# A change to a kernel

A Trainium2 kernel in raw Bass. Each change is traced through the code before it is run; then its result is given, and at the end why.

## The inputs

From the reference program:

~~~python
kernel_name = 'mk_flamingo_gated_d1_seqx_r4_635fb9'
~~~

The reference program's inputs, by name, type and shape:

~~~text
x: float32 [32, 128, 512]
ctx_512: float32 [32, 128, 128]
g_xattn: float32 [1]
g_ffn: float32 [1]
L0_xattn_Wq: float32 [2048, 512]
L0_xattn_w_kc_q: float32 [16, 128, 384]
L0_xattn_w_kc_kv: float32 [16, 128, 128]
L0_xattn_W_qr: float32 [16, 384, 64]
L0_xattn_W_kr: float32 [16, 128, 64]
L0_xattn_Wo: float32 [512, 2048]
L0_ffn_router: float32 [512, 8]
L0_ffn_w_up_gate: float32 [8, 512, 704]
L0_ffn_w_down: float32 [8, 352, 512]
L0_ffn_shared_w_up_gate: float32 [512, 2816]
L0_ffn_shared_w_down: float32 [1408, 512]
~~~

## The kernel

This version passes the check below. Parts that the changes do not touch are left out, as marked.

~~~python
from contextlib import ExitStack
import concourse.bass as bass
from concourse import mybir
F32 = mybir.dt.float32
BF16 = mybir.dt.bfloat16
I32 = mybir.dt.int32
ALU = mybir.AluOpType
ACT = mybir.ActivationFunctionType
AX = mybir.AxisListType
P = 128
NB = 32
S = 128
D = 512
KT = D // P
H = 16
R = 64
DQ = 384
NPAIR = H // 2
UPB = 4
NU = NB * UPB
NG = NB // 2
EPS = 1e-5
RSQRT_SEED = float(0x5F3759DF)
RSQRT_OPS = 17
E = 8
I = 352
CAP = 1280
J = 1408
JT = J // P
SLICE = KT * 2 * P + D
PIECE = SLICE // 2
IT = 3
IW = [P, P, I - 2 * P]
XW = KT * 2 * I + IT * D
XPIECE = XW // 4
TPX = CAP // P
NQ = E * TPX // 2
HI, LO = 0, 1
PASSES = ((HI, HI), (HI, LO), (LO, HI))
FIRST_STEP, LOOP_STEP, LOOPS, LAST_STEP = -24, 16, 5, 135
FFN_FIRST = 98
BODY = 16
def build(nc, x, kv_t, kv_n, gates, Wq, w_qk, W_qr, W_kr, w_kv, Wo_t, router, tables, ident, w_shared, w_expert,
          route_const, token_ids, out):
    ctx = ExitStack()
    with ctx:
        def sem(name):
            return ctx.enter_context(nc.semaphore(name))
        def bank(name):
            return ctx.enter_context(nc.psum_tensor(name, [P, 512], F32))
        ARENA = 52900
        arena = ctx.enter_context(nc.sbuf_tensor("arena", [P, ARENA], F32))
        taken = [0]
        def words(n):
            at = taken[0]
            taken[0] += n
            assert taken[0] <= ARENA, taken[0]
            return arena[:, at:at + n]
        def halves(region):
            return region.bitcast(BF16)
        ident_sb = words(P)
        table_sb = words(4 * P)
        router_sb = words(KT * E)
        gate_sb = words(2)
        tanh_sb = words(2)
        route_sb = words(2 * P + E)
        token_sb = words(NB).bitcast(I32)
        one, waited = words(1), words(16)
        zero_ids = words(E * CAP // P).bitcast(I32)
        logits = words(NB * E).rearrange("p (b e) -> p b e", e=E)
        slot_of = words(2 * NB).bitcast(I32).rearrange("p (b c) -> p b c", c=2)
        scatter_to = words(2 * NB).bitcast(I32).rearrange("p (b c) -> p b c", c=2)
        weight_of = words(2 * NB).rearrange("p (b c) -> p b c", c=2)
        bm_at = taken[0]
        B_region = words(2 * KT * H * R // 2)
        B_w = halves(B_region).rearrange("p (l t n) -> p l t n", l=2, t=KT)
        M_region = words(2 * H * D // 2)
        M_w = halves(M_region).rearrange("p (l h n) -> p l h n", l=2, h=H)
        BM_region = arena[:, bm_at:taken[0]]
        k_region = words(2 * NPAIR * 512)
        work_at = taken[0]
        Kr_w = halves(words(H * R)).rearrange("p (l n) -> p l n", l=2)
        q_region = words(2 * NPAIR * 256)
        qT = [halves(q_region[:, g * 2048:(g + 1) * 2048]).rearrange("p (l m n) -> p l m n", l=2, m=NPAIR)
              for g in range(2)]
        kblk = [halves(k_region[:, g * 4096:(g + 1) * 4096]).rearrange("p (l m b n) -> p l m b n", l=2, m=NPAIR, b=2)
                for g in range(2)]
        xT1_region = words(2 * KT * 256)
        xT1 = [halves(xT1_region[:, g * 1024:(g + 1) * 1024]).rearrange("p (l t n) -> p l t n", l=2, t=KT)
               for g in range(2)]
        kvT_region = words(2 * 256)
        kvT = [halves(kvT_region[:, g * 256:(g + 1) * 256]).rearrange("p (l n) -> p l n", l=2) for g in range(2)]
        kvN_region = words(2 * 256)
        kvN = [halves(kvN_region[:, g * 256:(g + 1) * 256]).rearrange("p (l b n) -> p l b n", l=2, b=2)
               for g in range(2)]
        kvT_raw = words(512).rearrange("p (r n) -> p r n", r=2)
        kvN_raw = words(256).rearrange("p (b n) -> p b n", b=2)
        rope_a = words(256)
        rope_b = words(256)
        prob_region = words(4 * 512)
        prob = prob_region.rearrange("p (u h n) -> p u h n", u=4, h=4)
        kr_at = taken[0]
        pT_region = words(512)
        pT = halves(pT_region).rearrange("p (l n) -> p l n", l=2)
        cT_region = words(512)
        cT = halves(cT_region).rearrange("p (l h n) -> p l h n", l=2, h=4)
        neg_max = words(16).rearrange("p (u h) -> p u h", u=4)
        den = words(16).rearrange("p (u h) -> p u h", u=4)
        rden = words(16).rearrange("p (u h) -> p u h", u=4)
        x_ln = words(2 * D).rearrange("p (b n) -> p b n", b=2)
        xn1 = words(2 * D).rearrange("p (b n) -> p b n", b=2)
        x1 = words(2 * D).rearrange("p (b n) -> p b n", b=2)
        factor_at = taken[0]
        xn2 = words(2 * D).rearrange("p (b n) -> p b n", b=2)
        xT32 = words(2 * D).rearrange("p (b n) -> p b n", b=2)
        xT2 = [halves(words(D)).rearrange("p (l t n) -> p l t n", l=2, t=KT) for _ in range(2)]
        stats = words(4 * 6).rearrange("p (c n) -> p c n", c=4)
        mean = words(4)
        mean_dif = words(4)
        var_eps = words(4)
        shifted = words(4)
        rstd = words(4)
        newton = words(4)
        work_region = arena[:, work_at:taken[0]]
        stage = words(2 * H * (D // 2 + 32))
        wqk_sb = stage[:, 0:3 * H * P].rearrange("p (t h k) -> p t h k", t=3, h=H)
        wqr_sb = stage[:, 3 * H * P:3 * H * (P + R)].rearrange("p (t h r) -> p t h r", t=3, h=H)
        Wq_sb = M_region.rearrange("p (h d) -> p h d", h=H)
        A_w = halves(prob_region[:, 0:H * R]).rearrange("p (l h r) -> p l h r", l=2, h=H)
        Wq_w = [halves(r).rearrange("p (l h d) -> p l h d", l=2, h=H // 2) for r in (k_region[:, 4096:], stage[:, 0:4096])]
        assert pT_region.shape == cT_region.shape
        kr_stage = arena[:, kr_at:kr_at + H * R]
        wo_wkv = words(4 * (D + P))
        mf_ring = wo_wkv.rearrange("p (s n) -> p s n", s=4)
        assert factor_at + 4 * (D + P) <= taken[0]
        mf_w = halves(arena[:, factor_at:factor_at + 4 * (D + P)]).rearrange("p (s l n) -> p s l n", s=4, l=2)
        wsh_raw = wo_wkv[:, 0:3 * PIECE].rearrange("p (s n) -> p s n", s=3)
        wsh = [halves(stage[:, i * SLICE:(i + 1) * SLICE]).rearrange("p (l n) -> p l n", l=2) for i in range(6)]
        wsh += [halves(k_region[:, i * SLICE:(i + 1) * SLICE]).rearrange("p (l n) -> p l n", l=2) for i in range(5)]
        wx = [halves(BM_region[:, i * XW:(i + 1) * XW]).rearrange("p (l n) -> p l n", l=2) for i in range(2)]
        spare = [BM_region[:, 2 * XW:], work_region]
        used = [0, 0]
        def reuse(n, r=1):
            at = used[r]
            used[r] += n
            assert used[r] <= spare[r].shape[1], (used, spare[r].shape)
            return spare[r][:, at:at + n]
# ... lines 148 to 172 left out
        score_bank = [bank("score0"), bank("score1")]
        t_bank = bank("t_bank")
        c_bank = bank("c_bank")
# ... lines 176 to 179 left out
        def piece_bank(q):
            return score_bank[1] if q % 2 == 1 and q < 8 else p_bank
# ... lines 182 to 187 left out
        x1_d = nc.dram_tensor("x1_d", [NB, S, D], F32, kind="Internal").ap()
        xn2_d = nc.dram_tensor("xn2_d", [NB, S, D], F32, kind="Internal").ap()
        xT2_d = nc.dram_tensor("xT2_d", [NB, P, 2 * D], BF16, kind="Internal").ap()
        y_d = nc.dram_tensor("y_d", [8, S, D], F32, kind="Internal").ap()
        slot_token_d = nc.dram_tensor("slot_token_d", [E * CAP, 1], I32, kind="Internal").ap()
        xrow_d = nc.dram_tensor("xrow_d", [E * CAP, D], F32, kind="Internal").ap()
# ... lines 194 to 200 left out
        wq_hi, wq_lo = sem("wq_hi"), [sem("wq_lo_even"), sem("wq_lo_odd")]
        mf_hi, mf_lo = sem("mf_hi"), sem("mf_lo")
        m_mm, m_hi, m_lo = sem("m_mm"), sem("m_hi"), sem("m_lo")
        tanh_done, kblk_zero = sem("tanh_done"), sem("kblk_zero")
        xln_in, kvt_in, kvn_in = sem("xln_in"), sem("kvt_in"), sem("kvn_in")
        xres_in = [sem("xres_in0"), sem("xres_in1")]
        x1_out = [sem("x1_out0"), sem("x1_out1")]
        xn2_out = [sem("xn2_out0"), sem("xn2_out1")]
        xT2_out = [sem("xT2_out0"), sem("xT2_out1")]
        scored, maxed, exped, inverted, normed = (sem("scored"), sem("maxed"), sem("exped"), sem("inverted"),
                                                  sem("normed"))
        pt_mm, pt_hi, pt_lo = sem("pt_mm"), sem("pt_hi"), sem("pt_lo")
        ct_mm, ct_hi, ct_lo = sem("ct_mm"), sem("ct_hi"), sem("ct_lo")
        o_mm, x1_done = sem("o_mm"), sem("x1_done")
        pr_mm, pr_hi, pr_lo = sem("pr_mm"), sem("pr_hi"), sem("pr_lo")
        ln_mm = {"l1": sem("l1_mm"), "l2": sem("l2_mm")}
        ln_up = {"l1": sem("l1_up"), "l2": sem("l2_up")}
        ln_lo = {"l1": sem("l1_lo"), "l2": sem("l2_lo")}
        lg_mm, lg_up = sem("lg_mm"), sem("lg_up")
        stat1, stat2 = sem("stat1"), sem("stat2")
        rsqrt_step, xn1_ready, xn2_ready = sem("rsqrt_step"), sem("xn1_ready"), sem("xn2_ready")
# ... lines 222 to 230 left out
        zeroed, ids_zero, scattered = sem("zeroed"), sem("ids_zero"), sem("scattered")
# ... lines 232 to 241 left out
        def wait(eng, s, c, per, it):
            if it is None:
                if c > 0:
                    eng.wait_ge(s, c)
            else:
                assert c > 0
                eng.wait_ge(s, it * per + c)
        def at(c, per, it):
            return c if it is None else it * per + c
        def run_steps(eng, step, last=LAST_STEP):
            for k in range(-12, LOOP_STEP):
                step(k, None)
            with eng.Fori(0, LOOPS) as it:
                for k in range(LOOP_STEP, LOOP_STEP + BODY):
                    step(k, it)
            for k in range(LOOP_STEP + BODY * LOOPS, last + 1):
                step(k, None)
        def within(i, n):
            return 0 <= i < n
        def run_shared(eng, step):
            for v in range(22, 33):
                step(v, None)
            with eng.Fori(0, 2) as it:
                for v in range(33, 55):
                    step(v, it)
            for v in range(77, 89):
                step(v, None)
        def run_experts(eng, step, first=-1):
            for k in range(first, 3):
                step(k, None)
            with eng.Fori(0, 3) as it:
                for k in range(3, 13):
                    step(k, it)
            for k in range(33, NQ + 1):
                step(k, None)
        def attention_over(eng):
            for s, c in ((o_mm, NB), (x1_done, NB), (lg_mm, NB), (lg_up, NB), (xn2_ready, NB), (ln_lo["l2"], NB),
                         (ropeN_step, 6 * NG)):
                eng.wait_ge(s, c)
            for p in range(2):
                for s in (x1_out, xn2_out, xT2_out):
                    eng.wait_ge(s[p], 16 * NB // 2)
        @block.sync
        def _(sp):
            def step(k, it):
                m = k % 8
                if m == 1:
                    g = (k + 23) // 8
                    if within(g, NG):
                        wait(sp, ropeT_step, 5 * g, 10, it)
                        sp.dma_start(kvT_raw, kv_t[at(g, 2, it)]).then_inc(kvt_in, 16)
                if m == 5:
                    g = (k + 11) // 8
                    if within(g, NG):
                        wait(sp, ropeN_step, 6 * g, 12, it)
                        sp.dma_start(kvN_raw, kv_n[at(g, 2, it)]).then_inc(kvn_in, 16)
                if k % 4 == 0 and within(k // 4 - 1, NB):
                    b = k // 4 - 1
                    wait(sp, x1_done, b + 1, 4, it)
                    sp.dma_start(x1_d[at(b, 4, it)], x1[:, b % 2, :]).then_inc(x1_out[b % 2], 16)
                if m == 2:
                    g = (k + 22) // 8
                    if within(g, NG):
                        wait(sp, xn1_ready, 2 * g, 4, it)
                        sp.dma_start(x_ln, x_g[at(g, 2, it)]).then_inc(xln_in, 16)
                    g = k // 8 - 1
                    for b in (2 * g, 2 * g + 1):
                        if within(b, NB):
                            wait(sp, xn2_ready, b + 1, 4, it)
                            sp.dma_start(xn2_d[at(b, 4, it)], xn2[:, b % 2, :]).then_inc(xn2_out[b % 2], 16)
                    for b in (2 * g + 2, 2 * g + 3):
                        if within(b, NB):
                            wait(sp, x1_out[b % 2], 16 * (b // 2), 32, it)
                            wait(sp, xn2_ready, b - 1, 4, it)
                            sp.dma_start(x1[:, b % 2, :], x[at(b, 4, it)]).then_inc(xres_in[b % 2], 16)
                if m in (6, 7):
                    b = 2 * (k // 8 - 1) + m - 6
                    if within(b, NB):
                        wait(sp, ln_lo["l2"], b + 1, 4, it)
                        sp.dma_start(xT2_d[at(b, 4, it)],
                                     xT2[b % 2].rearrange("p l t n -> p (l t n)")).then_inc(xT2_out[b % 2], 16)
                if -12 <= k < -8:
                    load_m(2 * (k + 12) + 8)
                    load_m(2 * (k + 12) + 9)
                if it is None and within(k - FFN_FIRST + 1, 12):
                    load_wsh(k - FFN_FIRST + 1)
            x_g = x.rearrange("(g b) s d -> g s b d", b=2)
            wo_h = Wo_t.rearrange("(h k) n -> h k n", h=H)
            def load_m(h):
                wait(sp, mf_lo, h - 3, 0, None)
                sp.dma_start(mf_ring[:, h % 4, 0:D], wo_h[h]).then_inc(wo_in[h % 4], 16)
                sp.dma_start(mf_ring[:, h % 4, D:], w_kv[h]).then_inc(wo_in[h % 4], 16)
            def load_wsh(n):
                sp.wait_ge(m_mm, H)
                wait(sp, wsh_lo, n - 2, 0, None)
                sp.dma_start(wsh_raw[:, n % 3, :], w_shared[n // 2, :, (n % 2) * PIECE:(n % 2 + 1) * PIECE])\
                    .then_inc(wsh_in[n % 3], 16)
            def load_wx(n, it):
                wait(sp, wx_lo, n - 1, 8, it)
                sp.dma_start(wx_raw[:, n % 2, :], w_x[at(n // 4, 2, it), n % 4]).then_inc(wx_in[n % 2], 16)
# ... lines 342 to 344 left out
            def load_a(c):
                heads = slice(4 * c, 4 * c + 4)
                sp.dma_start(wqk_sb[:, :, heads, :].rearrange("p t h k -> p t (h k)"), w_qk4[c]).then_inc(wa_in[c], 16)
                sp.dma_start(wqr_sb[:, :, heads, :].rearrange("p t h r -> p t (h r)"), W_qr4[c]).then_inc(wa_in[c], 16)
# ... lines 349 to 351 left out
            step(-23, None)
            sp.dma_start(ident_sb, ident).then_inc(table_in, 16)
            sp.dma_start(table_sb, tables).then_inc(table_in, 16)
            load_a(2)
# ... lines 356 to 370 left out
            sp.wait_ge(zeroed, 2)
            sp.dma_start(slot_token_d.rearrange("(p c) o -> p (c o)", p=P), zero_ids).then_inc(ids_zero, 16)
            xT2_g = xT2_d.rearrange("(g b) p n -> g p b n", b=4)
            for h in range(4, 8):
                load_m(h)
            run_steps(sp, step, NU - 2)
            sp.wait_ge(scored, NU)
            sp.dma_start(xs[0], xT2_g[0]).then_inc(xs_in[0], 16)
            for k in range(NU - 1, LAST_STEP + 1):
# ... lines 380 to 396 left out
            def load_ids(e, it):
                wait(sp, xt_mm, 5 * (e - 1), 10, it)
                sp.dma_start(ids[:, e % 2, :], ids_e[at(e, 2, it)]).then_inc(ids_in[e % 2], 16)
# ... lines 400 to 441 left out
            def store_out(t, c, it):
                wait(sp, comb_2, c + 1, 8, it)
                sp.dma_start(out[at(t, 8, it)], y_sb[:, t % 4, :]).then_inc(y_out, 16)
# ... lines 445 to 450 left out
        def _(pe):
            def step(k, it):
# ... lines 453 to 463 left out
                        for a, w in PASSES:
                            mm = pe.matmul(o_bank[b % 2][:, :], lhsT=cT[:, a, h, :], rhs=M_w[:, w, 4 * hg + h, :],
                                           start=(hg == 0 and n == 0), stop=(hg == 3 and n == 11))
                            n += 1
                    if hg == 3:
                        mm.then_inc(o_mm, 1)
                u = k + 1
                if within(u, NU):
                    g, b = u // 8, u // 4
                    wait(pe, pt_lo, u + 1, 16, it)
                    wait(pe, ct_lo, u, 16, it)
                    if u % 8 == 0:
                        wait(pe, ropeN_step, 6 * (g + 1), 12, it)
                    for n, (a, w) in enumerate(PASSES):
                        mm = pe.matmul(c_bank[:, :], lhsT=kvN[g % 2][:, a, b % 2, :], rhs=pT[:, w, :],
                                       start=(n == 0), stop=(n == 2))
                    mm.then_inc(ct_mm, 1)
                u = k + 2
                if within(u, NU):
                    wait(pe, normed, u + 1, 16, it)
                    wait(pe, pt_lo, u, 16, it)
                    for h in range(4):
                        mm = pe.transpose(t_bank[:, h * S:(h + 1) * S], prob[:, u % 4, h, :], ident_sb)
                    mm.then_inc(pt_mm, 1)
                u = k + 4
                if within(u, NU):
                    g, b, hg = u // 8, u // 4, u % 4
                    wait(pe, exped, u - 1, 16, it)
                    wait(pe, pr_lo, 8 * g + 2 * hg + 2, 16, it)
                    for pr in range(2):
                        mp = 2 * hg + pr
                        for n, (a, w) in enumerate(PASSES):
                            mm = pe.matmul(score_bank[u % 2][:, pr * 256:(pr + 1) * 256],
                                           lhsT=qT[g % 2][:, a, mp, (b % 2) * S:(b % 2 + 1) * S],
                                           rhs=kblk[g % 2][:, w, mp, b % 2, :], start=(n == 0), stop=(n == 2))
                    mm.then_inc(scored, 1)
                q = k + 12
                if within(q, 8 * NG):
# ... lines 502 to 529 left out
            def misc_free(t1, b, bl, it):
                for s, c, top in ((ln_lo["l1"], t1, NB), (ln_up["l2"], b, NB), (lg_up, bl, NB)):
                    wait(pe, s, min(c, top) if it is None else c, 4, it)
            def misc(k, it):
                m = k % 8
# ... lines 535 to 556 left out
            def ln_transposes(rows, done):
                for t in range(KT):
                    mm = pe.transpose(m_bank[:, t * P:(t + 1) * P], rows[:, t * P:(t + 1) * P], ident_sb)
                mm.then_inc(done, 1)
            def fuse_m(h):
                pe.wait_ge(mf_lo, h + 1)
                if h < 2:
                    pe.wait_ge(b_lo, 5 + h)
                else:
                    pe.wait_ge(m_lo, h - 1)
                for n, (a, w) in enumerate(PASSES):
                    mm = pe.matmul(o_bank[h % 2][:, :], lhsT=mf_w[:, h % 4, a, D:], rhs=mf_w[:, h % 4, w, 0:D],
                                   start=(n == 0), stop=(n == 2))
                mm.then_inc(m_mm, 1)
# ... lines 571 to 708 left out
            def shared_step(v, it):
                if 22 < v < 88:
                    gate_up(v, it)
                if v > 22:
                    down(v - 1, it)
            run_shared(pe, shared_step)
        @block.scalar
        def _(act):
            def step(k, it):
                m = k % 8
                u = k + 1
                if within(u, NU):
                    wait(act, ct_mm, u + 1, 16, it)
                    act.copy(cT[:, HI].rearrange("p h n -> p (h n)"), c_bank[:, :]).then_inc(ct_hi, 1)
                u = k + 2
                if within(u, NU):
                    wait(act, pt_mm, u + 1, 16, it)
                    act.copy(pT[:, HI, :], t_bank[:, :]).then_inc(pt_hi, 1)
                if k % 2 == 1:
                    upper_piece(k + 12, it)
                u = k + 4
                if within(u, NU):
                    wait(act, maxed, u + 1, 16, it)
                    for h in range(4):
                        mm = act.activation(prob[:, u % 4, h, :], score_bank[u % 2][:, h * S:(h + 1) * S], ACT.Exp,
                                            bias=neg_max[:, u % 4, h:h + 1], accum_out=den[:, u % 4, h:h + 1])
                    mm.then_inc(exped, 1)
                if k % 2 == 0:
                    upper_piece(k + 12, it)
                if -12 <= k < -4:
                    for h in (2 * (k + 12), 2 * (k + 12) + 1):
                        act.wait_ge(m_mm, h + 1)
                        act.copy(M_w[:, HI, h, :], o_bank[h % 2][:, :]).then_inc(m_hi, 1)
                    for h in (2 * (k + 12) + 4, 2 * (k + 12) + 5):
                        if h < H:
                            upper_mf(h)
                c = k // 8
                if m in (2, 3):
                    t1 = 2 * (c + 2) + m - 2
                    if within(t1, NB):
                        g = t1 // 2
                        wait(act, ln_mm["l1"], t1 + 1, 4, it)
                        act.copy(xT1[g % 2][:, HI, :, (t1 % 2) * S:(t1 % 2 + 1) * S],
                                 m_bank[:, :].rearrange("p (t n) -> p t n", t=KT)).then_inc(ln_up["l1"], 1)
                if m in (4, 5):
                    b = 2 * (c - 1) + m - 4
                    if within(b, NB):
                        wait(act, ln_mm["l2"], b + 1, 4, it)
                        wait(act, ln_lo["l2"], b - 1, 4, it)
                        wait(act, xT2_out[b % 2], 16 * (b // 2), 32, it)
                        act.copy(xT32[:, b % 2, :], m_bank[:, :])
                        act.copy(xT2[b % 2][:, HI].rearrange("p t n -> p (t n)"),
                                 m_bank[:, :]).then_inc(ln_up["l2"], 1)
                if m in (6, 7):
                    b = 2 * (c - 1) + m - 6
                    if within(b, NB):
                        wait(act, lg_mm, b + 1, 4, it)
                        act.copy(logits[:, b, :] if it is None else logits[:, bass.ds(at(b, 4, it), 1), :],
                                 m_bank[:, 0:E] if it is None else
                                 m_bank[:, 0:E].rearrange("p (o e) -> p o e", o=1)).then_inc(lg_up, 1)
                if it is None and within(k - FFN_FIRST, 12):
                    split_wsh(k - FFN_FIRST)
            def upper_mf(h):
                act.wait_ge(wo_in[h % 4], 32 * (h // 4 + 1))
                wait(act, m_mm, h - 3, 0, None)
                act.copy(mf_w[:, h % 4, HI, :], mf_ring[:, h % 4, :]).then_inc(mf_hi, 1)
            def upper_piece(q, it):
                if within(q, 8 * NG):
                    wait(act, pr_mm, q + 1, 16, it)
                    g, j = q // 8, q % 8
                    jp = slice(2 * (j // 2), 2 * (j // 2) + 2)
                    src = piece_bank(q)
                    if j % 2 == 0:
                        act.copy(qT[g % 2][:, HI, jp, :],
                                 src[:, :].rearrange("p (m n) -> p m n", m=2)).then_inc(pr_hi, 1)
                    else:
                        if q in (1, 9):
                            act.wait_ge(kblk_zero, 1 + q // 9)
                        for s in range(2):
                            i = act.copy(kblk[g % 2][s * R:(s + 1) * R, HI, jp, :, s * S:(s + 1) * S],
                                         src[s * R:(s + 1) * R, :].rearrange("p (m b n) -> p m b n", m=2, b=2))
                        i.then_inc(pr_hi, 1)
            def split_wsh(n):
                act.wait_ge(wsh_in[n % 3], 16 * (n // 3 + 1))
                act.copy(wsh[n // 2][:, HI, (n % 2) * PIECE:(n % 2 + 1) * PIECE], wsh_raw[:, n % 3, :])\
                    .then_inc(wsh_hi, 1)
            def split_wx(n, it):
                e, r = n // 4, n % 4
                wait(act, wx_in[n % 2], 16 * (n // 2 + 1), 64, it)
                if r == 0:
                    wait(act, xd_mm, 10 * (e - 1), 20, it)
                act.copy(wx[e % 2][:, HI, r * XPIECE:(r + 1) * XPIECE], wx_raw[:, n % 2, :]).then_inc(wx_hi, 1)
            def upper_a(half):
                act.wait_ge(a_mm, half + 1)
                act.copy(A_w[:, HI, 8 * half:8 * half + 8, :].rearrange("p h r -> p (h r)"),
                         ab_bank[half][:, :]).then_inc(a_hi, 1)
            def upper_wq(h):
                if h % 4 == 0:
                    act.wait_ge(wq_in[h // 4], 16)
                act.copy(Wq_w[h // 8][:, HI, h % 8, :], Wq_sb[:, h, :]).then_inc(wq_hi, 1)
            def upper_b(n):
                act.wait_ge(b_mm, n + 1)
                act.copy(B_w[:, HI, n % KT, (n // KT) * 512:(n // KT + 1) * 512],
                         ab_bank[(n + 2) % 4][:, :]).then_inc(b_hi, 1)
# ... lines 813 to 824 left out
            act.wait_ge(kr_in, 16)
            act.copy(Kr_w[:, HI, :], kr_stage).then_inc(kr_hi, 1)
            act.wait_ge(const_in, 64)
            act.activation(tanh_sb, gate_sb, ACT.Tanh).then_inc(tanh_done, 1)
            for n in range(4, 8):
                upper_b(n)
            def silu_step(v, it):
                wait(act, gu_mm, v + 1, 22, it)
                act.activation(silu[v % 2], gate_bank[v % 2][:, :], ACT.Silu).then_inc(silu_done, 1)
            run_steps(act, step, NU + 3)
            silu_step(0, None)
            for k in range(NU + 4, LAST_STEP + 1):
                step(k, None)
            silu_step(1, None)
            attention_over(act)
            for v in range(1, 22):
                if v == 4:
                    act.wait_ge(ranked, 1)
                    act.copy(rt_rank, gate_bank[0][:, 0:N8])
                    act.copy(rt_count, gate_bank[0][:, N8:2 * N8]).then_inc(rank_up, 1)
                if v > 1:
                    silu_step(v, None)
# ... lines 847 to 849 left out
                if v == 3:
                    act.wait_ge(gap_done, 1)
                    act.activation(rt_exp, rt_gap, ACT.Exp).then_inc(exp_done, 1)
                if 16 <= v < 20:
                    split_wx(v - 16, None)
# ... lines 855 to 874 left out
            def row_out(n1, it):
                wait(act, xd_mm, n1 + 1, 20, it)
                wait(act, xo_out[n1 % 4], 16 * (n1 // 4), 80, it)
                act.copy(xo[:, n1 % 4, :], xd_bank[n1 % 2][:, :]).then_inc(xo_up, 1)
            expert_step(-1, None)
            silu_step(22, None)
            run_experts(act, expert_step, 0)
            def shared_step(v, it):
                if 22 < v < 88:
                    silu_step(v, it)
            run_shared(act, shared_step)
        @block.vector
        def _(dve):
            def lower(dst, src, hi):
                return dve.tensor_tensor(dst, src, hi, ALU.subtract)
            def step(k, it):
# ... lines 891 to 893 left out
                def links(*which):
                    if m in (0, 1) and (within(g2, NG) or within(g1, NG)):
                        for i in which:
                            rsqrt_link(i, g2, g1, it)
                u = k + 3
                if within(u, NU):
                    wait(dve, exped, u + 1, 16, it)
                    dve.reciprocal(rden[:, u % 4, :], den[:, u % 4, :]).then_inc(inverted, 1)
                links(*((1, 2) if m == 0 else (10, 11)))
                if k % 4 == 3 and within(k // 4, NB):
# ... lines 904 to 907 left out
                        dve.wait_ge(tanh_done, 1)
                    dve.scalar_tensor_tensor(out=x1[:, b % 2, :], in0=o_bank[b % 2][:, :], scalar=tanh_sb[:, 0:1],
                                             in1=x1[:, b % 2, :], op0=ALU.mult, op1=ALU.add).then_inc(x1_done, 1)
                u = k + 1
                if within(u, NU):
                    wait(dve, ct_hi, u + 1, 16, it)
                    lower(cT[:, LO].rearrange("p h n -> p (h n)"), c_bank[:, :],
                          cT[:, HI].rearrange("p h n -> p (h n)")).then_inc(ct_lo, 1)
                links(*((3, 4) if m == 0 else (12, 13)))
                u = k + 2
                if within(u, NU):
                    wait(dve, pt_hi, u + 1, 16, it)
                    lower(pT[:, LO, :], t_bank[:, :], pT[:, HI, :]).then_inc(pt_lo, 1)
                links(*((5,) if m == 0 else (14,)))
                u = k + 4
                if within(u, NU):
                    wait(dve, scored, u + 1, 16, it)
                    dve.tensor_reduce(neg_max[:, u % 4, :], score_bank[u % 2][:, :].rearrange("p (h n) -> p h n", h=4),
                                      AX.X, ALU.max, negate=True).then_inc(maxed, 1)
                links(*((6, 7) if m == 0 else (15, 16)))
                q = k + 12
                if within(q, 8 * NG):
# ... lines 930 to 953 left out
                if -12 <= k < -4:
                    for h in (2 * (k + 12), 2 * (k + 12) + 1):
                        dve.wait_ge(m_hi, h + 1)
                        lower(M_w[:, LO, h, :], o_bank[h % 2][:, :], M_w[:, HI, h, :]).then_inc(m_lo, 1)
                if k % 4 == 3 and within(k // 4, NB):
                    b = k // 4
# ... lines 960 to 1003 left out
            def norms(g2, g1, it):
                if within(g2, NG) or within(g1, NG):
                    wait(dve, rsqrt_step, RSQRT_OPS * (g1 + 1), 2 * RSQRT_OPS, it)
                if within(g1, NG):
                    for s in range(2):
                        wait(dve, ln_mm["l1"], 2 * g1 + s - 1, 4, it)
                        dve.tensor_scalar(xn1[:, s, :], x_ln[:, s, :], mean[:, 2 + s:3 + s],
                                          rstd[:, 2 + s:3 + s], ALU.subtract, ALU.mult).then_inc(xn1_ready, 1)
                if within(g2, NG):
                    for s in range(2):
# ... lines 1014 to 1016 left out
                        dve.tensor_scalar(xn2[:, s, :], x1[:, s, :], mean[:, s:s + 1], rstd[:, s:s + 1],
                                          ALU.subtract, ALU.mult).then_inc(xn2_ready, 1)
            def lower_a(half):
                dve.wait_ge(a_hi, half + 1)
                lower(A_w[:, LO, 8 * half:8 * half + 8, :].rearrange("p h r -> p (h r)"), ab_bank[half][:, :],
                      A_w[:, HI, 8 * half:8 * half + 8, :].rearrange("p h r -> p (h r)")).then_inc(a_lo, 1)
            def lower_wq(h):
                dve.wait_ge(wq_hi, h + 1)
                lower(Wq_w[h // 8][:, LO, h % 8, :], Wq_sb[:, h, :], Wq_w[h // 8][:, HI, h % 8, :])\
                    .then_inc(wq_lo[0], 1)
            def lower_b(n):
                dve.wait_ge(b_hi, n + 1)
                cols = slice((n // KT) * 512, (n // KT + 1) * 512)
                lower(B_w[:, LO, n % KT, cols], ab_bank[(n + 2) % 4][:, :], B_w[:, HI, n % KT, cols]).then_inc(b_lo, 1)
            for k in range(FIRST_STEP, -14):
                step(k, None)
# ... lines 1033 to 1041 left out
            dve.wait_ge(kr_hi, 1)
            lower(Kr_w[:, LO, :], kr_stage, Kr_w[:, HI, :]).then_inc(kr_lo, 1)
            for n in range(4, 8):
                lower_b(n)
            run_steps(dve, step)
            def hidden(v, it):
                wait(dve, silu_done, v + 1, 22, it)
                dve.tensor_tensor(h32[v % 2], silu[v % 2], up_bank[v % 2][:, :], ALU.mult).then_inc(h_mul, 1)
                wait(dve, h_mul, v + 1, 22, it)
                dve.tensor_copy(hsh[v % 2][:, HI, :], h32[v % 2]).then_inc(h_hi, 1)
                wait(dve, h_hi, v + 1, 22, it)
                lower(hsh[v % 2][:, LO, :], h32[v % 2], hsh[v % 2][:, HI, :]).then_inc(h_lo, 1)
            def add_shared(g, it):
                if g < 7:
                    wait(dve, acc_mm, g + 1, 2, it)
                wait(dve, y_in, 16 * (g + 1 if it is None and g < 2 else g + 3), 32, it)
                for t in range(4):
                    if g == 7:
                        dve.wait_ge(comb_2, 28 + t + 1)
                        dve.wait_ge(acc_mm, 8 + t)
                    dve.scalar_tensor_tensor(out=y_sb[:, t, :], in0=acc_bank[t][:, :], scalar=tanh_sb[:, 1:2],
                                             in1=y_sb[:, t, :], op0=ALU.mult, op1=ALU.add).then_inc(y_done, 1)
# ... lines 1064 to 1077 left out
            def link(ins):
                links[0] += 1
                ins.then_inc(route_step, 1)
                dve.wait_ge(route_step, links[0])
            def tiles(v):
                return v.unsqueeze(2).broadcast_to([P, NB, E])
            def per(v):
                return v.rearrange("p (b e) -> p b e", e=E)
            def choose():
# ... lines 1087 to 1098 left out
                dve.tensor_tensor(mask32, rt_hot[:, 0, :], rt_hot[:, 1, :], ALU.add).then_inc(masked, 1)
                dve.tensor_tensor(rt_gap, rt_top[:, 1, :], rt_top[:, 0, :], ALU.subtract).then_inc(gap_done, 1)
                dve.memset(rt_sum[:, 0, 0:P], 0.0)
                link(dve.memset(rt_sum[:, 1, 0:P], 0.0))
            def place():
# ... lines 1104 to 1114 left out
                link(dve.tensor_tensor(rt_share[:, 1, :], rt_share[:, 0, :], rt_exp, ALU.mult))
            def slots(c):
                link(dve.tensor_tensor(rt_a, rt_hot[:, c, :], rt_b, ALU.mult))
                link(dve.tensor_reduce(rt_pos, per(rt_a), AX.X, ALU.add))
# ... lines 1119 to 1126 left out
                link(dve.tensor_scalar(rt_c, rt_share[:, c, :], tanh_sb[:, 1:2], None, ALU.mult))
                dve.tensor_tensor(weight_of[:, :, c], rt_c, rt_valid, ALU.mult).then_inc(routed, 1)
                dve.wait_ge(routed, c + 1)
            hidden(0, None)
            hidden(1, None)
            def lower_wsh(n):
                dve.wait_ge(wsh_hi, n + 1)
                cols = slice((n % 2) * PIECE, (n % 2 + 1) * PIECE)
                lower(wsh[n // 2][:, LO, cols], wsh_raw[:, n % 3, :], wsh[n // 2][:, HI, cols]).then_inc(wsh_lo, 1)
            attention_over(dve)
            lower_wsh(12)
# ... lines 1138 to 1178 left out
            def shared_step(v, it):
                g, m = v // JT, v % JT
                if 22 < v < 88:
                    hidden(v, it)
                if m == 0 and g > 2:
                    add_shared(g - 1, it)
                if v >= 84 and v < 88:
                    add_experts(28 + v - 84, None)
                if 24 <= v < 32:
                    add_experts(v - 24, None)
                if v >= 34 and 1 <= m <= 4:
                    add_experts(4 * (g - 1) + m - 1, it)
            run_shared(dve, shared_step)
        @block.gpsimd
        def _(pool):
            tab = table_sb.rearrange("p (i n) -> p i n", i=4)
            def both(t):
                return tab[:, t, :].unsqueeze(1).broadcast_to([P, 2, P])
            def step(k, it):
                m = k % 8
                c = k // 8
                if -12 <= k < -6:
                    lower_mf(2 * (k + 12) + 4)
                    lower_mf(2 * (k + 12) + 5)
                if k == -6:
                    pool.wait_ge(b_mm, 4)
                    pool.memset(k_region[:, 4096:8192], 0.0).then_inc(kblk_zero, 1)
                u = k + 3
                if within(u, NU):
                    wait(pool, inverted, u + 1, 16, it)
                    pool.tensor_tensor(prob[:, u % 4], prob[:, u % 4],
                                       rden[:, u % 4, :].unsqueeze(2).broadcast_to([P, 4, S]),
                                       ALU.mult).then_inc(normed, 1)
                if m in (4, 5):
                    b = 2 * (c - 1) + m - 4
                    if within(b, NB):
                        wait(pool, ln_up["l2"], b + 1, 4, it)
                        pool.tensor_tensor(xT2[b % 2][:, LO].rearrange("p t n -> p (t n)"), xT32[:, b % 2, :],
                                           xT2[b % 2][:, HI].rearrange("p t n -> p (t n)"),
                                           ALU.subtract).then_inc(ln_lo["l2"], 1)
                if m == 0 and within(c + 2, NG):
                    g = c + 2
                    raw = kvT_raw.rearrange("p r (b n) -> p r b n", b=2)
                    a, b = (r.rearrange("p (b n) -> p b n", b=2) for r in (rope_a, rope_b))
                    base = 5 * g
                    def link(ins, i):
                        ins.then_inc(ropeT_step, 1)
                        wait(pool, ropeT_step, base + i, 10, it)
                    wait(pool, kvt_in, 16 * (g + 1), 32, it)
                    wait(pool, pr_mm, 8 * (g - 1), 16, it)
                    wait(pool, ropeN_step, max(6 * (g - 3) + 6, 0), 12, it)
                    link(pool.tensor_tensor(a, raw[:, 0], both(0), ALU.mult), 1)
                    link(pool.tensor_tensor(b, raw[:, 1], both(1), ALU.mult), 2)
                    link(pool.tensor_tensor(kvT[g % 2][:, HI, :], rope_a, rope_b, ALU.add), 3)
                    link(pool.tensor_tensor(a, a, b, ALU.add), 4)
                    link(pool.tensor_tensor(kvT[g % 2][:, LO, :], rope_a, kvT[g % 2][:, HI, :], ALU.subtract), 5)
                if m == 4 and within((k + 4) // 8, NG):
                    g = (k + 4) // 8
                    a, b = (r.rearrange("p (b n) -> p b n", b=2) for r in (rope_a, rope_b))
                    base = 6 * g
                    def link(ins, i):
                        ins.then_inc(ropeN_step, 1)
                        wait(pool, ropeN_step, base + i, 12, it)
                    wait(pool, kvn_in, 16 * (g + 1), 32, it)
                    wait(pool, ct_mm, 8 * (g - 1), 16, it)
                    hf = P // 2
                    link(pool.tensor_tensor(a, kvN_raw, both(2), ALU.mult), 1)
                    link(pool.tensor_tensor(b[:, :, 0:hf], kvN_raw[:, :, hf:P],
                                            tab[:, 3, 0:hf].unsqueeze(1).broadcast_to([P, 2, hf]), ALU.mult), 2)
                    link(pool.tensor_tensor(b[:, :, hf:P], kvN_raw[:, :, 0:hf],
                                            tab[:, 3, hf:P].unsqueeze(1).broadcast_to([P, 2, hf]), ALU.mult), 3)
                    link(pool.tensor_tensor(kvN[g % 2][:, HI], a, b, ALU.add), 4)
                    link(pool.tensor_tensor(a, a, b, ALU.add), 5)
                    link(pool.tensor_tensor(kvN[g % 2][:, LO], a, kvN[g % 2][:, HI], ALU.subtract), 6)
                if it is None and within(k - FFN_FIRST, 12):
                    lower_wsh(k - FFN_FIRST)
            def lower_mf(h):
                pool.wait_ge(mf_hi, h + 1)
                pool.tensor_tensor(mf_w[:, h % 4, LO, :], mf_ring[:, h % 4, :], mf_w[:, h % 4, HI, :],
                                   ALU.subtract).then_inc(mf_lo, 1)
            def lower_wsh(n):
                pool.wait_ge(wsh_hi, n + 1)
                cols = slice((n % 2) * PIECE, (n % 2 + 1) * PIECE)
                pool.tensor_tensor(wsh[n // 2][:, LO, cols], wsh_raw[:, n % 3, :], wsh[n // 2][:, HI, cols],
                                   ALU.subtract).then_inc(wsh_lo, 1)
            pool.memset(zero_ids, 0).then_inc(zeroed, 1)
            pool.memset(one, 1.0).then_inc(zeroed, 1)
            pool.memset(k_region[:, 0:4096], 0.0).then_inc(kblk_zero, 1)
# ... lines 1267 to 1270 left out
            for h in range(1, H, 2):
                pool.wait_ge(wq_hi, h + 1)
                pool.tensor_tensor(Wq_w[h // 8][:, LO, h % 8, :], Wq_sb[:, h, :], Wq_w[h // 8][:, HI, h % 8, :],
                                   ALU.subtract).then_inc(wq_lo[1], 1)
            for h in range(4):
                lower_mf(h)
            pool.wait_ge(const_in, 64)
            run_steps(pool, step)
            def wait_first(s, c, per, it, i):
                wait(pool, s, c, per, it)
                if it is not None:
                    pool.tensor_tensor(waited[:, i:i + 1], one, one, ALU.add)
            attention_over(pool)
            pool.wait_ge(routed, 2)
            pool.wait_ge(ids_zero, 16)
            for b in range(NB):
                for c in range(2):
# ... lines 1288 to 1291 left out
            def lower_wx(n, it):
                e, cols = n // 4, slice((n % 4) * XPIECE, (n % 4 + 1) * XPIECE)
                wait(pool, wx_hi, n + 1, 8, it)
                pool.tensor_tensor(wx[e % 2][:, LO, cols], wx_raw[:, n % 2, :], wx[e % 2][:, HI, cols],
                                   ALU.subtract).then_inc(wx_lo, 1)
            for n in range(4):
                lower_wx(n, None)
            xn2_rows = xn2_d.rearrange("b s d -> (b s) d")
            def gather(q, it):
                e = q // 5
                if q % 5 == 0:
                    wait_first(ids_in[e % 2], 16 * (e // 2 + 1), 16, it, 10 + e % 2)
                wait_first(xt_mm, q - 1, 10, it, q % 10)
                for b in range(2):
                    i = 2 * (q % 5) + b
                    pool.indirect_dma_start(
                        out=xg[q % 2][:, b, :], out_offset=None, in_=xn2_rows,
                        in_offset=bass.IndirectOffsetOnAxis(ap=ids[:, e % 2, i:i + 1], axis=0))\
                        .then_inc(xg_in[q % 2], 16)
            def expert_step(k, it):
                if k == -1:
                    gather(0, None)
                e = (k + 4) // 5
                if 1 <= e < E and (k + 4) % 5 < 4:
                    lower_wx(4 * e + (k + 4) % 5, it)
                if within(k + 2, NQ):
                    gather(k + 2, it)
            run_experts(pool, expert_step)
            def gather_rows(s, it):
                wait_first(comb_2, 4 * s, 8, it, 12 + s % 2)
                cols = at(4 * s, 8, it)
                src = lambda v: (v[:, cols:cols + 4, :] if it is None else v[:, bass.ds(cols, 4), :])
                pool.tensor_copy(weight_now.rearrange("p (b c) -> p b c", c=2), src(weight_of))
                pool.tensor_copy(slot_now.rearrange("p (b c) -> p b c", c=2), src(slot_of)).then_inc(now_done, 1)
                wait_first(now_done, s + 1, 2, it, 14 + s % 2)
                for i in range(8):
                    pool.indirect_dma_start(out=r_sb[:, i, :], out_offset=None, in_=xrow_d,
                                            in_offset=bass.IndirectOffsetOnAxis(ap=slot_now[:, i:i + 1], axis=0))\
                        .then_inc(r_in, 16)
            def shared_step(v, it):
                g, m = v // JT, v % JT
                if v in (22, 28):
                    gather_rows(0 if v == 22 else 1, None)
                if v == 32:
                    gather_rows(2, None)
                if v >= 34 and m == 5 and g < 8:
                    gather_rows(g, it)
# ... lines 1339 to 1343 left out
def kernel(**inputs):
# ... lines 1345 to 1383 left out
    args = [nc.dram_tensor(k, a.shape, mybir.dt.from_np(a.dtype), kind="ExternalInput").ap()
            for k, a in arrays.items()]
    out = nc.dram_tensor("result", (NB, S, D), F32, kind="ExternalOutput").ap()
# ... lines 1387 to 1390 left out
~~~

## The check

Each version is built for the chip and then run in the instruction-level simulator with its race detector on. The run must end, and the outputs must be finite and agree with the reference within bounds. A version can fail by a data race, a semaphore race, a deadlock, NaN or inf, wrong values, a read of memory that it has not written, or a refusal by the build. The simulator fills memory that was never written with NaN and refuses most reads of bytes that still belong to an earlier tile.

## Change 1, to the kernel above

~~~diff
--- before.py
+++ after.py
@@ -48,12 +48,12 @@
             return ctx.enter_context(nc.semaphore(name))
         def bank(name):
             return ctx.enter_context(nc.psum_tensor(name, [P, 512], F32))
-        ARENA = 52900
+        ARENA = 53200
         arena = ctx.enter_context(nc.sbuf_tensor("arena", [P, ARENA], F32))
         taken = [0]
         def words(n):
             at = taken[0]
-            taken[0] += n
+            taken[0] += (n + 7) // 8 * 8
             assert taken[0] <= ARENA, taken[0]
             return arena[:, at:at + n]
         def halves(region):
@@ -66,11 +66,9 @@
         route_sb = words(2 * P + E)
         token_sb = words(NB).bitcast(I32)
         one, waited = words(1), words(16)
-        zero_ids = words(E * CAP // P).bitcast(I32)
-        logits = words(NB * E).rearrange("p (b e) -> p b e", e=E)
-        slot_of = words(2 * NB).bitcast(I32).rearrange("p (b c) -> p b c", c=2)
-        scatter_to = words(2 * NB).bitcast(I32).rearrange("p (b c) -> p b c", c=2)
-        weight_of = words(2 * NB).rearrange("p (b c) -> p b c", c=2)
+        logits_region = words(NB * E)
+        logits = logits_region.rearrange("p (b e) -> p b e", e=E)
+        zero_ids = logits_region[:, 0:E * CAP // P].bitcast(I32)
         bm_at = taken[0]
         B_region = words(2 * KT * H * R // 2)
         B_w = halves(B_region).rearrange("p (l t n) -> p l t n", l=2, t=KT)
@@ -97,11 +95,13 @@
         kvN_raw = words(256).rearrange("p (b n) -> p b n", b=2)
         rope_a = words(256)
         rope_b = words(256)
-        prob_region = words(4 * 512)
-        prob = prob_region.rearrange("p (u h n) -> p u h n", u=4, h=4)
+        prob_region = words(2 * 512)
+        prob = prob_region.rearrange("p (u h n) -> p u h n", u=2, h=4)
+        share = [halves(words(512)).rearrange("p (l h n) -> p l h n", l=2, h=4) for _ in range(2)]
+        pT = [halves(words(512)).rearrange("p (l n) -> p l n", l=2)]
         kr_at = taken[0]
         pT_region = words(512)
-        pT = halves(pT_region).rearrange("p (l n) -> p l n", l=2)
+        pT.append(halves(pT_region).rearrange("p (l n) -> p l n", l=2))
         cT_region = words(512)
         cT = halves(cT_region).rearrange("p (l h n) -> p l h n", l=2, h=4)
         neg_max = words(16).rearrange("p (u h) -> p u h", u=4)
@@ -132,6 +132,8 @@
         kr_stage = arena[:, kr_at:kr_at + H * R]
         wo_wkv = words(4 * (D + P))
         mf_ring = wo_wkv.rearrange("p (s n) -> p s n", s=4)
+        slots = wo_wkv[:, 3 * PIECE:3 * PIECE + 6 * NB].rearrange("p (k b c) -> p k b c", k=3, c=2)
+        slot_of, scatter_to, weight_of = slots[:, 0].bitcast(I32), slots[:, 1].bitcast(I32), slots[:, 2]
         assert factor_at + 4 * (D + P) <= taken[0]
         mf_w = halves(arena[:, factor_at:factor_at + 4 * (D + P)]).rearrange("p (s l n) -> p s l n", s=4, l=2)
         wsh_raw = wo_wkv[:, 0:3 * PIECE].rearrange("p (s n) -> p s n", s=3)
@@ -207,9 +209,9 @@
         x1_out = [sem("x1_out0"), sem("x1_out1")]
         xn2_out = [sem("xn2_out0"), sem("xn2_out1")]
         xT2_out = [sem("xT2_out0"), sem("xT2_out1")]
-        scored, maxed, exped, inverted, normed = (sem("scored"), sem("maxed"), sem("exped"), sem("inverted"),
-                                                  sem("normed"))
-        pt_mm, pt_hi, pt_lo = sem("pt_mm"), sem("pt_hi"), sem("pt_lo")
+        scored, maxed, exped, inverted = sem("scored"), sem("maxed"), sem("exped"), sem("inverted")
+        share_hi, share_lo = sem("share_hi"), sem("share_lo")
+        pt_in, turn_begun = [sem("pt_in0"), sem("pt_in1")], sem("turn_begun")
         ct_mm, ct_hi, ct_lo = sem("ct_mm"), sem("ct_hi"), sem("ct_lo")
         o_mm, x1_done = sem("o_mm"), sem("x1_done")
         pr_mm, pr_hi, pr_lo = sem("pr_mm"), sem("pr_hi"), sem("pr_lo")
@@ -285,6 +287,13 @@
         def _(sp):
             def step(k, it):
                 m = k % 8
+                u = k + 3
+                if within(u, NU):
+                    wait(sp, share_lo, u + 1, 16, it)
+                    if it is not None:
+                        sp.sem_inc(turn_begun, 1)
+                    sp.dma_start_transpose(pT[u % 2].rearrange("p l (h n) -> p (l h) n", h=4),
+                                           share[u % 2].rearrange("p l h n -> p (l h n)")).then_inc(pt_in[u % 2], 16)
                 if m == 1:
                     g = (k + 23) // 8
                     if within(g, NG):
@@ -470,21 +479,14 @@
                 u = k + 1
                 if within(u, NU):
                     g, b = u // 8, u // 4
-                    wait(pe, pt_lo, u + 1, 16, it)
+                    wait(pe, pt_in[u % 2], 16 * (u // 2 + 1), 128, it)
                     wait(pe, ct_lo, u, 16, it)
                     if u % 8 == 0:
                         wait(pe, ropeN_step, 6 * (g + 1), 12, it)
                     for n, (a, w) in enumerate(PASSES):
-                        mm = pe.matmul(c_bank[:, :], lhsT=kvN[g % 2][:, a, b % 2, :], rhs=pT[:, w, :],
+                        mm = pe.matmul(c_bank[:, :], lhsT=kvN[g % 2][:, a, b % 2, :], rhs=pT[u % 2][:, w, :],
                                        start=(n == 0), stop=(n == 2))
                     mm.then_inc(ct_mm, 1)
-                u = k + 2
-                if within(u, NU):
-                    wait(pe, normed, u + 1, 16, it)
-                    wait(pe, pt_lo, u, 16, it)
-                    for h in range(4):
-                        mm = pe.transpose(t_bank[:, h * S:(h + 1) * S], prob[:, u % 4, h, :], ident_sb)
-                    mm.then_inc(pt_mm, 1)
                 u = k + 4
                 if within(u, NU):
                     g, b, hg = u // 8, u // 4, u % 4
@@ -720,17 +722,14 @@
                 if within(u, NU):
                     wait(act, ct_mm, u + 1, 16, it)
                     act.copy(cT[:, HI].rearrange("p h n -> p (h n)"), c_bank[:, :]).then_inc(ct_hi, 1)
-                u = k + 2
-                if within(u, NU):
-                    wait(act, pt_mm, u + 1, 16, it)
-                    act.copy(pT[:, HI, :], t_bank[:, :]).then_inc(pt_hi, 1)
                 if k % 2 == 1:
                     upper_piece(k + 12, it)
                 u = k + 4
                 if within(u, NU):
                     wait(act, maxed, u + 1, 16, it)
+                    wait(act, share_lo, u - 1, 16, it)
                     for h in range(4):
-                        mm = act.activation(prob[:, u % 4, h, :], score_bank[u % 2][:, h * S:(h + 1) * S], ACT.Exp,
+                        mm = act.activation(prob[:, u % 2, h, :], score_bank[u % 2][:, h * S:(h + 1) * S], ACT.Exp,
                                             bias=neg_max[:, u % 4, h:h + 1], accum_out=den[:, u % 4, h:h + 1])
                     mm.then_inc(exped, 1)
                 if k % 2 == 0:
@@ -831,6 +830,7 @@
             def silu_step(v, it):
                 wait(act, gu_mm, v + 1, 22, it)
                 act.activation(silu[v % 2], gate_bank[v % 2][:, :], ACT.Silu).then_inc(silu_done, 1)
+            act.wait_ge(ids_zero, 16)
             run_steps(act, step, NU + 3)
             silu_step(0, None)
             for k in range(NU + 4, LAST_STEP + 1):
@@ -914,10 +914,14 @@
                     lower(cT[:, LO].rearrange("p h n -> p (h n)"), c_bank[:, :],
                           cT[:, HI].rearrange("p h n -> p (h n)")).then_inc(ct_lo, 1)
                 links(*((3, 4) if m == 0 else (12, 13)))
-                u = k + 2
+                u = k + 3
                 if within(u, NU):
-                    wait(dve, pt_hi, u + 1, 16, it)
-                    lower(pT[:, LO, :], t_bank[:, :], pT[:, HI, :]).then_inc(pt_lo, 1)
+                    wait(dve, share_hi, u + 1, 16, it)
+                    for h in range(4):
+                        i = dve.scalar_tensor_tensor(out=share[u % 2][:, LO, h, :], in0=prob[:, u % 2, h, :],
+                                                     scalar=rden[:, u % 4, h:h + 1], in1=share[u % 2][:, HI, h, :],
+                                                     op0=ALU.mult, op1=ALU.subtract)
+                    i.then_inc(share_lo, 1)
                 links(*((5,) if m == 0 else (14,)))
                 u = k + 4
                 if within(u, NU):
@@ -1206,9 +1210,10 @@
                 u = k + 3
                 if within(u, NU):
                     wait(pool, inverted, u + 1, 16, it)
-                    pool.tensor_tensor(prob[:, u % 4], prob[:, u % 4],
+                    wait(pool, pt_in[u % 2], 16 * (u // 2), 128, it)
+                    pool.tensor_tensor(share[u % 2][:, HI], prob[:, u % 2],
                                        rden[:, u % 4, :].unsqueeze(2).broadcast_to([P, 4, S]),
-                                       ALU.mult).then_inc(normed, 1)
+                                       ALU.mult).then_inc(share_hi, 1)
                 if m in (4, 5):
                     b = 2 * (c - 1) + m - 4
                     if within(b, NB):
~~~

### Trace

1. Hunks in order.
- The arena grows to 53200 words and each `words` request is rounded up to 8.
- `zero_ids` becomes the first 80 words of `logits`. `slot_of`, `scatter_to` and `weight_of` leave the head of the arena.
- `prob` drops from 4 slots to 2. `share` (2 bf16 buffers) and a second `pT` appear.
- The three slot arrays move to the tail of `wo_wkv`.
- `normed` and `pt_*` are replaced by `share_hi`, `share_lo`, `pt_in[2]` and `turn_begun`.
- SP issues a transposing DMA per unit. The PE transposes and the ACT copy out of `t_bank` go.
- ACT gains waits on `share_lo` and `ids_zero`. DVE computes the low half of `share`, and Pool the high half.

2. Space. The old visible requests are 1517 words up to `weight_of`, 20480 for B, M and k, 18784 from `Kr_w` to `newton`, 9216 for `stage` and 2560 for `wo_wkv`: 52557. The change removes 80+192 words and adds 512 (`prob` -1024, `share` +1024, `pT[0]` +512). Rounding adds 6+6+7 for `gate_sb`, `tanh_sb` and `one`, and 24 for six 4-word requests. The sum is 52840, below 53200. The arena takes 212800 bytes per partition, just under about 208 KiB. The Trainium skill's SBUF page gives about 208 KiB usable.

3. Is the transpose legal? The Trainium skill's DMA page asks for HWDGE, an SBUF destination, a 2-byte type, partitions in multiples of 16 and 32-byte alignment. SP issues it on bf16 with 128 partitions, and every offset is a multiple of 8 words, which is 32 bytes within the arena. The input is [128, 1024] and the output [128, 8, 128]. Block (l,h) sends `share[q,l,h,n]` to `pT[n,l,h*128+q]`, the layout which the old four PE transposes gave. The same page warns of two transposing streams. The printed lines issue transposes from SP alone, so only one stream is seen.

4. Who holds `pT[u%2]` when SP overwrites it? SP waits only for `share_lo` at u+1; the reader is PE's matmul for u-2. Take u=6, k=3. DVE in step 3 first runs `wait(dve, ct_hi, u + 1, ...)` for unit 4, which needs ACT's copy, which needs `ct_mm` 5. Only after that comes `share_lo` for unit 6. So the matmul of unit 4 has finished before SP is released. DVE program order closes it.

5. `share` reuse. Pool waits `pt_in[u % 2]` at `16 * (u // 2)` before writing HI. For u=2 that is 16 on `pt_in[0]`: unit 0's transpose has landed. DVE writes LO after `share_hi`, hence after the same event. It also means the DMA of u+2 is issued only after that of u has completed, so no two flights share one semaphore. In the loop, each parity gains 8 transposes per 16 units, which is 128, matching the period. At u=19 the count is 144, and the last, u=127, uses 16*64=1024 in total on `pt_in[1]`.

6. `prob` with two slots. ACT for u waits `share_lo` at u-1, meaning unit u-2 is done. DVE's final read of `prob[u%2]` is that instruction, and Pool's read precedes it through `share_hi`. `rden` is written by DVE and read back by DVE as a scalar; `inverted` to Pool and `share_hi` back to DVE put a completion wait between. The `[P,1]` scalar starts in the same quadrant as the other inputs. All operands are in SBUF, with fp32 and bf16 mixed, and nothing touches PSUM on Pool.

7. Can the new waits form a cycle? ACT step k needs DVE step k-1; DVE step k-1 needs Pool step k-1 and ACT's `ct_hi` of step k-1. Pool step k needs the transpose for unit k+1, issued in SP step k-2, at that step's head. Before it SP finishes step k-3: for m=1, `ropeT_step` 5g with g=c+3 needs Pool step 8c; for m=5, `ropeN_step` needs Pool step 8c+4; the `x1` store of b at k=4b+4 needs DVE step 4b+3; m=6,7 need Pool's m=4,5. All lie at earlier steps. In the other direction, DVE at k=8c+3 needs the `x1` load issued in SP step 8c+2, whose head needs DVE step 8c+2. That also points backwards. The placement of `norms` inside DVE's step is left out; `xn2_ready` is awaited by SP at m=2, after the links of m=0,1.

8. Start and end. The first transpose is at k=-3, when `load_m` is over (k<-8). The last is at k=124, and `run_steps(sp, step, NU - 2)` ends at 126, so none is lost. In-loop SP adds `sp.sem_inc(turn_begun, 1)`; no printed line waits on it, so it can meet no wait.

9. Does `kr_stage` still fit? `kr_at` follows `pT[0]`, so `kr_stage` covers `pT_region` plus `cT_region`, 1024 words. It is read by ACT and DVE before their `run_steps`, and `pT[1]` is written after `share_lo` 2. `A_w` takes `prob_region[:, 0:1024]`, now the whole region; ACT's `upper_b(4..7)` waits `b_mm` 8 before any exp.

10. `zero_ids` inside `logits`. Pool's memset precedes `zeroed`, and the DMA follows `sp.wait_ge(zeroed, 2)`. ACT writes logits after `act.wait_ge(ids_zero, 16)`. Could that wait block for ever? SP issues the DMA just before `load_m(4)`, whose data ACT's own step -12 requires through `upper_mf(4)`. SP's wait in `load_m(4)` needs only `mf_lo` 1. Lines 356 to 370 are left out, so what SP waits for earlier is unseen.

11. Slot arrays. They start at word 3*768=2304 and end at 2496 of 2560, behind `wsh_raw`. The old tenant, `mf_ring` slot 3, is drained by `mf_lo`, then `m_mm` and `m_lo`, long before routing. `slots[:, k]` keeps shape [P,32,2]. `slots` and `place` are partly left out, and no printed line puts anything else there.

12. Removed names. The printed users of `normed`, `pt_mm`, `pt_hi` and `pt_lo` are all replaced, and `t_bank` loses its printed users with them. PE's score matmul keeps its own `exped` wait. The precision scheme stays hi plus residual: LO is `prob*rden - HI`.

13. Weighing. No fault is found in the printed lines. The riskiest new access is the DMA write of `pT[u%2]` with no direct wait on its reader; DVE's `wait(dve, ct_hi, u + 1, 16, it)`, placed ahead of `share_lo`, closes it. What remains open is the left-out lines and the builder's view of the transpose. The forecast is a pass.

Verdict before the run: it passes the check (chance of passing: 77 in 100).

### Result

The version passed the check. It also gave the right result on a Trainium2 chip.

## Why change 1 passed

A near version failed with a data race:

~~~text
RaceCondition: Single-core race (core 0)
WRITE(arena) without proper synchronization with prior op READ(arena) that updates ids_zero to 16, but this WRITE only waited on ids_zero >= 0. The prior op is SDMA packets on HWDGE queue of SP (qSPDynamicHW) engines 0,1,2,3,4,5,6,7,8,9,10,11,12,13,14,15 (#31 on engine 0).
Prior Instruction I-86 :  SP DMACopy wait:S[zeroed]>=2 out=[dt.int32@slot_token_d_set:[[80, 128], [1, 80]]] in=[dt.int32@arena_set+39888:[[53200, 128], [1, 80]]] queue=qSPDynamicHW mode=Copy oob_is_err=True cce_op=AluOpType.bypass single_packet=False ant_dge_precooked=True  update:S[ids_zero]+=16
[cut]
~~~

From that version to this one:

~~~diff
--- before.py
+++ after.py
@@ -67,5 +67,7 @@
         token_sb = words(NB).bitcast(I32)
         one, waited = words(1), words(16)
-        logits = words(NB * E).rearrange("p (b e) -> p b e", e=E)
+        logits_region = words(NB * E)
+        logits = logits_region.rearrange("p (b e) -> p b e", e=E)
+        zero_ids = logits_region[:, 0:E * CAP // P].bitcast(I32)
         bm_at = taken[0]
         B_region = words(2 * KT * H * R // 2)
@@ -111,7 +113,5 @@
         factor_at = taken[0]
         xn2 = words(2 * D).rearrange("p (b n) -> p b n", b=2)
-        xT32_region = words(2 * D)
-        xT32 = xT32_region.rearrange("p (b n) -> p b n", b=2)
-        zero_ids = xT32_region[:, 2 * D - E * CAP // P:].bitcast(I32)
+        xT32 = words(2 * D).rearrange("p (b n) -> p b n", b=2)
         xT2 = [halves(words(D)).rearrange("p (l t n) -> p l t n", l=2, t=KT) for _ in range(2)]
         stats = words(4 * 6).rearrange("p (c n) -> p c n", c=4)
@@ -831,4 +831,5 @@
                 wait(act, gu_mm, v + 1, 22, it)
                 act.activation(silu[v % 2], gate_bank[v % 2][:, :], ACT.Silu).then_inc(silu_done, 1)
+            act.wait_ge(ids_zero, 16)
             run_steps(act, step, NU + 3)
             silu_step(0, None)
~~~

The change removes private words for `zero_ids` and lays them over the first 80 words of `logits`. SP's DMA `sp.dma_start(slot_token_d..., zero_ids).then_inc(ids_zero, 16)` still reads them after Pool's memset, so the first `logits` copy must not precede that read. `act.wait_ge(ids_zero, 16)`, ahead of `run_steps(act, ...)`, keeps it right: the printed `logits` writes come from ACT, later in its own stream.

The near version put `zero_ids` on the last 80 words of `xT32`, without that wait. Its message names the prior read, I-86, and a write to `arena` that "only waited on ids_zero >= 0"; the writer is cut off. `xT32` lies in the `mf_w` area: from `factor_at`, `zero_ids` took words 1968 to 2047, and `mf_w` slot 3 high takes 1920 to 2239. The writer is likely an ACT copy, in `upper_mf` or into `xT32`. That the present placement without the wait would race is not run.

The deciding rule is the message's: an engine's write over a DMA's source must be ordered after that DMA's completion. The skill's DMA page likewise makes the full increment of 16 the sign of completion. In the original kernel `zero_ids` had its own words, which protected it.

The trace in hindsight. The forecast was right. Step 10 decided it: it names the overlay of `zero_ids` on `logits`, quotes the ACT wait, and argues that the wait adds no new block, since SP issues the DMA before `load_m(4)`, whose data ACT's step -12 already needs; what SP waits for before the DMA it leaves open. Step 13 ranks `pT[u%2]` as riskiest instead; its reason in step 4 holds, as unit 6 waits for `ct_hi` 5. The sum 52840 and the counts 16, 144 and 1024 recount correctly. Steps 7, 10, 11 and 12 rested partly on left-out lines. The simulator pass settles that the new waits form no cycle there and that the build accepts the arena and the transpose; the right result on the chip is separate evidence.

To carry over. When a DMA source buffer is overlaid on another live buffer, find each engine's first write of the new tenant and check that it is ordered after the DMA's full completion count, for example by that engine's own wait or by a wait on work of another engine that had waited for it, and that this wait cannot block the DMA's own issue.
